# A change to a kernel

A Trainium2 kernel in raw Bass. Each change is traced through the code before it is run; then its result is given, and at the end why.

## The inputs

The reference program's inputs, by name, type and shape:

~~~text
L0_attn_x: float32 [4, 2048, 512]
L0_attn_wq: float32 [512, 512]
L0_attn_wk: float32 [512, 512]
L0_attn_wv: float32 [512, 512]
L0_attn_wo: float32 [512, 512]
L0_ffn_Wq: float32 [512, 512]
L0_ffn_bq: float32 [512]
L0_ffn_Wk: float32 [512, 512]
L0_ffn_bk: float32 [512]
L0_ffn_Wv: float32 [512, 512]
L0_ffn_bv: float32 [512]
L0_ffn_Wp: float32 [512, 512]
L0_ffn_bp: float32 [512]
L0_ffn_Wr: float32 [15, 512]
L0_ffn_br: float32 [15]
L0_ffn_Ws: float32 [2, 512]
L0_ffn_bs: float32 [2]
L0_ffn_temperature: float32 [16, 1, 1]
L0_ffn_query_embedding: float32 [16, 1, 32]
~~~

## The kernel

This version passes the check below. Parts that the changes do not touch are left out, as marked.

~~~python
from contextlib import ExitStack
import concourse.bass as bass
from concourse import mybir
F32 = mybir.dt.float32
F16 = mybir.dt.float16
BF16 = mybir.dt.bfloat16
I32 = mybir.dt.int32
ALU = mybir.AluOpType
ACT = mybir.ActivationFunctionType
AX = mybir.AxisListType
P = 128
B, S, D, H, HD = 4, 2048, 512, 16, 32
HG = P // HD
NG = H // HG
KC = D // P
NIG = B * NG
TT = S // P
NT = B * TT
BT = 4
BN = BT * P
NB = S // BN
QN = 512
NQ = S // QN
NBLK = NIG * NB
W6 = 6 * P
Q_, K_, V_, LQ_, LK_, LV_ = range(6)
NR, NS = 15, 2
NL = NR + NS
# ... lines 29 to 31 left out
NFIN = 5
# ... lines 33 to 44 left out
FIRST, LAST = -NB, NBLK
# ... lines 46 to 49 left out
def prepared(s):
    n = s + NB
    return n if 0 <= n < NBLK else None
def trailing(s):
    p = s + NB - 1
    return p if 0 <= p < NBLK else None
def ended(s):
    return s - 1 if attends(s - 1) else None
# ... lines 58 to 81 stand in the diff
    whi_d, wlo_d = scratch("whi_scratch", [NG, P, 6 * BN]), scratch("wlo_scratch", [NG, P, 6 * BN])
    xhi_d, xlo_d = scratch("xhi_scratch", [NT, P, KC * P]), scratch("xlo_scratch", [NT, P, KC * P])
    ohi_d, olo_d = scratch("ohi_scratch", [NT, P, NG, P]), scratch("olo_scratch", [NT, P, NG, P])
    hhi_d, hlo_d = scratch("hhi_scratch", [NT, P, NG, P]), scratch("hlo_scratch", [NT, P, NG, P])
    rden_d, rdl_d, rq_d = (nc.dram_tensor(name, [HG, BT * P], F32, kind="Internal").ap()
                           for name in ("rden_scratch", "rdl_scratch", "rq_scratch"))
    with ExitStack() as ctx:
# ... lines 89 to 99 left out
        def sb(name, shape, dt=F32):
            off = cursor[0]
            cursor[0] += size(shape, dt)
            return at(name, shape, dt, off)
# ... lines 104 to 109 left out
        bp, bg = sb("bp", [P, D]), sb("bg", [P, NL])
# ... lines 111 to 117 left out
        s_o, s_g, u_o, u_h, u_g = (sb(n, [P, 1]) for n in ("s_o", "s_g", "u_o", "u_h", "u_g"))
# ... lines 119 to 126 left out
        w_hi, w_lo = sb("w_hi", [P, 6, KC, P], F16), sb("w_lo", [P, 6, KC, P], F16)
        x_hi, x_lo = ([sb(f"{n}{i}", [P, BT, KC, P], F16) for i in range(2)] for n in ("x_hi", "x_lo"))
        fin = [sb(f"fin{i}", [P, 2, KC, P], F16) for i in range(NFIN)]
        y = [sb(f"y{i}", [P, D]) for i in range(2)]
# ... lines 131 to 137 stand in the diff
        mrow = sb("mrow", [P, S], F16)
        mone = sb("mone", [P, P], F16)
# ... lines 140 to 148 left out
        hm, rden, rden_c = sb("hm", [P, QN]), sb("rden", [P, QN]), sb("rden_c", [HG * BT, P])
        h_hi, h_lo = sb("h_hi", [P, QN], F16), sb("h_lo", [P, QN], F16)
        qb, sq = sb("qb", [P, BN]), sb("sq", [P, BN])
        rq_c, rq = sb("rq_c", [HG * BT, P]), sb("rq", [P, BN])
# ... lines 153 to 160 left out
        rdl_c, rdl, o1 = sb("rdl_c", [HG * BT, P]), sb("rdl", [P, BN]), sb("o1", [P, BN])
# ... lines 162 to 180 left out
        OUT = 4
        X1, X0, X2 = bank[5], bank[6], bank[7]
# ... lines 183 to 189 left out
        den_out, den_in, rden_out, rden_in, dl_out, dl_in, rdl_out, rdl_in, rq_out, rq_in = (
            sem(n) for n in ("den_out", "den_in", "rden_out", "rden_in", "dl_out", "dl_in", "rdl_out", "rdl_in", "rq_out", "rq_in"))
        settled, pool_const, dve_const, act_const, pool_pow = (
            sem(n) for n in ("settled", "pool_const", "dve_const", "act_const", "pool_pow"))
# ... lines 194 to 202 left out
        k_proj, khi_done, klo_done, ksq_done, kmax_mm, kmax_red = (
            sem(n) for n in ("k_proj", "khi_done", "klo_done", "ksq_done", "kmax_mm", "kmax_red"))
        q_proj, qb_done, ssq_mm, ss_kept, rn_done, rns_done, rq_mm, rq_kept, qs_done, qhi_done, qlo_done = (
            sem(n) for n in ("q_proj", "qb_done", "ssq_mm", "ss_kept", "rn_done", "rns_done", "rq_mm", "rq_kept", "qs_done",
                             "qhi_done", "qlo_done"))
        v_proj, v_kept = sem("v_proj"), sem("v_kept")
        kmx1_ready, bound_turned, bound_dve, flag_ready = (
            sem(n) for n in ("kmx1_ready", "bound_turned", "bound_dve", "flag_ready"))
        ql_proj, kl_proj, ql_part, kl_part, phq_done, phk_done, phk_turned, pk_kept = (
            sem(n) for n in ("ql_proj", "kl_proj", "ql_part", "kl_part", "phq_done", "phk_done", "phk_turned", "pk_kept"))
        scan_done, pz_ready, dl_mm, dl_kept, rdl_done = (sem(n) for n in ("scan_done", "pz_ready", "dl_mm", "dl_kept", "rdl_done"))
        at_done, am_ready, kv_done, kv_kept, state_ready, num_done, num_kept, o1_ready, ohi_done, olo_done = (
            sem(n) for n in ("at_done", "am_ready", "kv_done", "kv_kept", "state_ready", "num_done", "num_kept", "o1_ready", "ohi_done",
                             "olo_done"))
        scan_staged, scan_scored, scan_max, scan_turned, scan_row, scan_dve = (
            sem(n) for n in ("scan_staged", "scan_scored", "scan_max", "scan_turned", "scan_row", "scan_dve"))
        scored, exped, weighted, summed, out_kept, den_done, den_kept, rden_done, hm_done, hhi_done, hlo_done = (
            sem(n) for n in ("scored", "exped", "weighted", "summed", "out_kept", "den_done", "den_kept", "rden_done", "hm_done",
                             "hhi_done", "hlo_done"))
        fin_used, lg_kept, gate_z, gate_exp, gain_ready, f_dve, y_biased, yo_done, y_done = (
            sem(n) for n in ("fin_used", "lg_kept", "gate_z", "gate_exp", "gain_ready", "f_dve", "y_biased", "yo_done", "y_done"))
# ... lines 224 to 234 left out
        def _(sp):
# ... lines 236 to 253 left out
            def load_x(t):
                if t >= 2:
                    sp.wait_ge(x_turned, t - 1)
                sp.dma_start(x_in[t % 2][:], x_d[t // TT, token_rows(t), :]).then_inc(xt_loaded[t % 2], 16)
            def store_x(t):
                sp.wait_ge(xhi_kept, t + 1)
                sp.dma_start(xhi_d[t], xt_hi[t % 2][:].rearrange("p k n -> p (k n)")).then_inc(xt_stored[t % 2], 16)
                sp.wait_ge(xlo_kept, t + 1)
                sp.dma_start(xlo_d[t], xt_lo[t % 2][:].rearrange("p k n -> p (k n)")).then_inc(xt_stored[t % 2], 16)
            def load_block(n):
                first = (n // (NB * NG) * NB + n % NB) * BT
                for i in range(2):
                    sp.wait_ge(xt_stored[i], (first + BT) // 2 * 32)
                if n >= 2:
                    sp.wait_ge(ql_proj, n - 1)
                for tile, src in ((x_hi, xhi_d), (x_lo, xlo_d)):
                    sp.dma_start(tile[n % 2][:].rearrange("p t k n -> p t (k n)"),
                                 src[first:first + BT].rearrange("t p e -> p t e")).then_inc(xb_loaded[n % 2], 16)
            def load_weights(g, *mats):
                for a in mats:
                    sp.dma_start(w_hi[:, a].rearrange("p k n -> p (k n)"), whi_d[g, :, a * BN:(a + 1) * BN]).then_inc(w_loaded[a], 16)
                    sp.dma_start(w_lo[:, a].rearrange("p k n -> p (k n)"), wlo_d[g, :, a * BN:(a + 1) * BN]).then_inc(w_loaded[a], 16)
# ... lines 276 to 278 left out
            def store_o(n):
                sp.wait_ge(ohi_done, n + 1)
                sp.dma_start(ohi_d[block_tiles(n)].rearrange("t p n -> p t n"), o_hi[:].rearrange("p (t n) -> p t n", t=BT)
                             ).then_inc(o_stored, 16)
                sp.wait_ge(olo_done, n + 1)
                sp.dma_start(olo_d[block_tiles(n)].rearrange("t p n -> p t n"), o_lo[:].rearrange("p (t n) -> p t n", t=BT)
                             ).then_inc(o_stored, 16)
            def store_h_hi(m):
                sp.wait_ge(hhi_done, m + 1)
                sp.dma_start(hhi_d[block_tiles(m)].rearrange("t p n -> p t n"), h_hi[:].rearrange("p (t n) -> p t n", t=BT)
                             ).then_inc(h_stored, 16)
            def store_h_lo(m):
                sp.wait_ge(hlo_done, m + 1)
                sp.dma_start(hlo_d[block_tiles(m)].rearrange("t p n -> p t n"), h_lo[:].rearrange("p (t n) -> p t n", t=BT)
                             ).then_inc(h_stored, 16)
# ... lines 294 to 303 left out
            def load_y(t):
                if t >= 2:
                    sp.wait_ge(y_stored[t % 2], t // 2 * 16)
                sp.dma_start(y[t % 2][:], x_d[t // TT, token_rows(t), :]).then_inc(y_loaded[t % 2], 16)
            def store_y(t):
                sp.wait_ge(y_done, t + 1)
                sp.dma_start(out_d[t // TT, token_rows(t), :], y[t % 2][:]).then_inc(y_stored[t % 2], 16)
# ... lines 311 to 325 left out
            def pack(dst, scratch_d, src, out_sem, in_sem, i):
                sp.dma_start(scratch_d, src[::HD, :]).then_inc(out_sem, 16)
                sp.wait_ge(out_sem, (i + 1) * 16)
                sp.dma_start(dst[:], scratch_d.rearrange("h (t n) -> (h t) n", t=BT)).then_inc(in_sem, 16)
            def spread(dst, scratch_d, src, out_sem, in_sem, i, used):
                sp.dma_start(scratch_d.rearrange("h (t n) -> (h t) n", t=BT), src).then_inc(out_sem, 16)
# ... lines 332 to 405 stand in the diff
                sp.wait_ge(xt_stored[i], NT // 2 * 32)
            sp.wait_ge(o_stored, NBLK * 32)
            sp.wait_ge(h_stored, NBLK * 32)
        @block.gpsimd
        def _(pool):
# ... lines 411 to 437 left out
            def add_bias(t):
                pool.wait_ge(y_loaded[t % 2], (t // 2 + 1) * 16)
                g_.tensor_tensor(y[t % 2][:], y[t % 2][:], bp[:], ALU.add).then_inc(y_biased, 1)
            for t in range(TT):
# ... lines 442 to 456 stand in the diff
            s_ = nc.scalar
            act.wait_ge(temp_neg, 1)
            s_.activation(tnt[:], tnt[:], ACT.Exp).then_inc(act_const, 1)
            act.wait_ge(temp_one, 1)
            s_.activation(tnt[:], tnt[:], ACT.Ln).then_inc(act_const, 1)
            for g in range(NG):
                act.wait_ge(wraw_in[g], 16)
                act.wait_ge(n2_done, g)
                s_.activation(wsq[:], w_raw[g][:], ACT.Square).then_inc(wsq_ready, 1)
            act.wait_ge(wop_in, 16)
            act.wait_ge(const_in, N_CONST)
            for i in range(2):
                act.wait_ge(n2_done, NG + i)
                for k in range(2):
                    ins = s_.activation(wsq_flat[:, k * 2 * D:(k + 1) * 2 * D].rearrange("p (a n) -> p a n", a=2),
# ... lines 472 to 506 left out
            def split_q(n):
                g = n // NB % NG
                act.wait_ge(qs_done, n + 1)
                s_.activation(q_hi[n % NRING][:], qb[:], ACT.Identity, bias=c2[:, g:g + 1]).then_inc(qhi_done, 1)
# ... lines 511 to 554 left out
            def keep_out(m):
                act.wait_ge(weighted, (m + 1) * TT)
                act.wait_ge(hlo_done, m)
                s_.activation(hm[:], bank[OUT], ACT.Copy).then_inc(out_kept, 1)
            def keep_den(m):
                act.wait_ge(den_done, m + 1)
                act.wait_ge(hm_done, m)
                s_.activation(rden[:], X2, ACT.Copy).then_inc(den_kept, 1)
            def split_h(m):
                g = m // NB % NG
                act.wait_ge(hm_done, m + 1)
                act.wait_ge(h_stored, m * 32)
                s_.activation(h_hi[:], hm[:], ACT.Identity, bias=bvs[:, g:g + 1]).then_inc(hhi_done, 1)
# ... lines 568 to 582 left out
            def gate_exps(f):
                act.wait_ge(gate_z, f + 1)
                s_.activation(z[:], z[:], ACT.Exp).then_inc(gate_exp, 1)
            def step(s, wide):
                n, p, mp, t = prepared(s), trailing(s), ended(s), norm_tile(s)
                for kt in range(TT):
# ... lines 589 to 616 left out
                    if kt == 8 and n is not None:
                        phi_parts(X0, (kl_proj, n + 1), kl_part, (phq_done, n))
                    if kt == 9 and mp is not None:
                        split_h(mp)
                    if kt == 10 and n is not None:
# ... lines 622 to 644 stand in the diff
                            with act.Fori(0, BT) as j:
                                act.wait_ge(scan_scored, ig * SCANS + h * TT + q * BT + j + 1)
                                act.sem_inc(settled, 1)
                                for i, src in enumerate((q_hi[r], q_lo[r])):
                                    ins = s_.activation(scan_q[rows32(h), i, :], src[rows32(h), bass.ds(j * P, P)], ACT.Copy)
                                ins.then_inc(scan_staged, 1)
                    for s in range(ig * NQ, (ig + 1) * NQ):
                        step(s, True)
                with act.Else():
# ... lines 654 to 661 stand in the diff
            t_ = nc.tensor
            pe.wait_ge(pool_const, POOL_CONST)
            for g in range(NG):
                pe.wait_ge(wsq_ready, g + 1)
                for a in range(2):
                    for k in range(KC):
                        last = t_.matmul(bank[2 * g + a][:, 0:3 * P], ones[:], wsq[:, k, a * 3 * P:(a + 1) * 3 * P],
                                         start=(k == 0), stop=(k == KC - 1))
                last.then_inc(n2_done, 1)
            pe.wait_ge(n2_kept, NG)
            for i in range(2):
                pe.wait_ge(wsq_ready, NG + i + 1)
                for k in range(2):
                    for a in range(2):
                        last = t_.matmul(bank[4 + a], ones[:], wsq_flat[:, (2 * k + a) * D:(2 * k + a + 1) * D],
# ... lines 677 to 716 left out
            def total(m):
                pe.wait_ge(summed, (m + 1) * N_ADDS)
                for h in range(HG):
                    last = t_.matmul(X2[rows32(h), :], ones_v[:], acc[:, h, :], start=True, stop=True)
                last.then_inc(den_done, 1)
# ... lines 722 to 752 left out
            def numerators(p):
                for j in range(BT):
# ... lines 755 to 757 left out
                    for h in range(HG):
                        last = t_.matmul(X1[rows32(h), cols128(j)], vl[:, j, rows32(h)], am[:, h, j, :], start=False, stop=True,
                                         skip_group_check=True)
                last.then_inc(num_done, 1)
            def turn_r(n):
                pe.wait_ge(rns_done, n + 1)
                t_.transpose(X1[0:HG * BT, 0:P], rns[:].rearrange("p h t -> p (h t)"), ident[:]).then_inc(rq_mm, 1)
            def sum_k(n):
                pe.wait_ge(ksq_done, n + 1)
                t_.matmul(X1[0:HG, :], headmask_b[:], ksq[:], start=True, stop=True).then_inc(kmax_mm, 1)
            def turn_phk(n):
                pe.wait_ge(phk_done, n + 1)
# ... lines 770 to 783 stand in the diff
                    pe.wait_ge(fin_loaded[u % NFIN], (u // NFIN + 1) * 32)
                    for k in range(KC):
                        for i, w in ((0, wg_hi), (0, wg_lo), (1, wg_hi)):
                            last = t_.matmul(bk[:, j * NL:(j + 1) * NL], fin[u % NFIN][:, i, k, :], w[:, k, :],
                                             start=(k == 0 and i == 0 and w is wg_hi), stop=(k == KC - 1 and i == 1))
                    last.then_inc(fin_used, 1)
            def score(m, kt, wide):
# ... lines 791 to 794 left out
                for kk, qq in ((kh, qh), (kh, ql), (kl, qh)):
                    for h in range(HG):
                        last = t_.matmul(bank[h], kk[rows32(h), cols128(kt)], qq[rows32(h), :], start=(kk is kh and qq is qh),
# ... lines 798 to 803 left out
            def weigh(m, kt):
                i = m * TT + kt
                pe.wait_ge(exped, 2 * i + 2)
                if kt == 0:
                    pe.wait_ge(out_kept, m)
                for h in range(HG):
                    last = t_.matmul(bank[OUT][rows32(h), :], v[m // NB % 2][:, kt, rows32(h)], prob[i % 3][:, h, :],
                                     start=(kt == 0), stop=(kt == TT - 1))
                last.then_inc(weighted, 1)
            def step(s, wide):
                n, p, mp, t = prepared(s), trailing(s), ended(s), norm_tile(s)
                for kt in range(TT):
# ... lines 816 to 822 left out
                    if kt == 0 and n is not None:
                        pe.wait_ge(dl_kept, n)
                        query(n)
                    if kt == 1:
# ... lines 827 to 834 stand in the diff
                            pe.wait_ge(den_kept, mp + 1)
                        sum_q(n)
                        key(n)
                    if kt == 3 and p is not None:
                        pe.wait_ge(am_ready, 2 * p + 2)
                        pe.wait_ge(dl_kept, p + 1)
# ... lines 841 to 868 left out
                    if kt == 8 and n is not None:
                        project(X0, LK_, n, (2, 3)).then_inc(kl_proj, 1)
                        if n % NB == NB - 1:
                            pe.wait_ge(rq_kept, n + 1)
                            pe.wait_ge(kmx1_ready, n // NB + 1)
                            t_.transpose(X1[0:1, 0:HG], kmx1[:], ident[0:HG, 0:HG]).then_inc(bound_turned, 1)
                    if kt == 9 and n is not None:
                        pe.wait_ge(w_loaded[LQ_], (n // NB + 1) * 32)
# ... lines 877 to 881 left out
                    if kt == 10 and n is not None:
                        project(X2, LQ_, n, (2, 3)).then_inc(ql_proj, 1)
                    if kt == 11:
                        if n is not None:
                            pe.wait_ge(rq_kept, n + 1)
# ... lines 887 to 893 stand in the diff
                    if kt == 12 and out_tile(s) is not None:
                        if n is not None:
                            pe.wait_ge(ql_part, n + 1)
                        if mp is not None:
# ... lines 898 to 903 stand in the diff
                        pe.wait_ge(ql_part, n + 1)
                        if out_tile(s) is not None:
                            pe.wait_ge(yo_done, out_tile(s) + 1)
                        if gate_block(s) is not None:
# ... lines 908 to 917 stand in the diff
                        pe.wait_ge(am_ready, 2 * n + 1)
                        key_query(n, 1)
                        pe.wait_ge(kv_kept, n + 1)
                        if out_tile(s) is not None:
# ... lines 922 to 935 stand in the diff
                        with pe.Fori(0, TT) as r:
                            pe.wait_ge(scan_staged, ig * SCANS + h * TT + r + 2)
                            pe.wait_ge(scan_row, ig * SCANS + h * TT + r + 1)
                            for i in range(4):
                                keys = slice(i * 512, (i + 1) * 512)
                                kh, kl = k_hi[ig % 2], k_lo[ig % 2]
                                for kk, qi in ((kh, 0), (kh, 1), (kl, 0)):
                                    last = t_.matmul(bank[i], scan_q[rows32(h), qi, :], kk[rows32(h), keys],
                                                     start=(kk is kh and qi == 0), stop=(kk is kl))
                            last.then_inc(scan_scored, 1)
                            pe.wait_ge(scan_max, ig * SCANS + h * TT + r + 2)
                            t_.transpose(X1[:, 0:P], scan_m[:], ident[:]).then_inc(scan_turned, 1)
                    pe.wait_ge(scan_row, (ig + 1) * SCANS + 1)
                    for s in range(ig * NQ, (ig + 1) * NQ):
                        step(s, True)
                with pe.Else():
                    pe.sem_inc(scan_scored, SCANS)
# ... lines 953 to 971 stand in the diff
            def linker(sem_):
                count = [0]
                def link(ins):
                    count[0] += 1
                    ins.then_inc(sem_, 1)
# ... lines 977 to 1158 left out
            def split_q(n):
                g = n // NB % NG
                dve.wait_ge(qs_done, n + 1)
                dve.wait_ge(qhi_done, n + 1)
                v_.scalar_tensor_tensor(q_lo[n % NRING][:], qb[:], c2[:, g:g + 1], q_hi[n % NRING][:], ALU.add, ALU.subtract
                                        ).then_inc(qlo_done, 1)
# ... lines 1165 to 1196 left out
            def weigh_z(p):
                dve.wait_ge(phq_done, p + 1)
                v_.tensor_tensor(zc[:], zc[:], phqT[:], ALU.mult).then_inc(pz_ready, 1)
# ... lines 1200 to 1225 left out
            def add_up(m, kt):
                i = m * TT + kt
                dve.wait_ge(exped, 2 * i + 2)
                if kt == 1:
                    dve.wait_ge(den_done, m)
                    v_.tensor_tensor(acc[:], prob[(i - 1) % 3][:], prob[i % 3][:], ALU.add).then_inc(summed, 1)
                else:
                    dve.wait_ge(summed, m * N_ADDS + kt - 1)
                    v_.tensor_tensor(acc[:], acc[:], prob[i % 3][:], ALU.add).then_inc(summed, 1)
            def invert_den(m):
                dve.wait_ge(den_in, (m + 1) * 16)
                v_.reciprocal(rden_c[:], rden_c[:]).then_inc(rden_done, 1)
            def divide_h(m):
                dve.wait_ge(rden_in, (m + 1) * 16)
                dve.wait_ge(out_kept, m + 1)
                v_.tensor_tensor(hm[:], hm[:], rden[:], ALU.mult).then_inc(hm_done, 1)
            def split_h(m):
                g = m // NB % NG
                dve.wait_ge(hhi_done, m + 1)
                dve.wait_ge(h_stored, m * 32)
                v_.scalar_tensor_tensor(h_lo[:], hm[:], bvs[:, g:g + 1], h_hi[:], ALU.add, ALU.subtract).then_inc(hlo_done, 1)
# ... lines 1247 to 1262 stand in the diff
                    ins = v_.max(top8[:, j, :], lg[:, j, 0:NR])
                fl(ins)
                fl(v_.tensor_reduce(smax[:], lg[:, :, NR:NL], AX.X, ALU.max))
                v_.tensor_tensor(z[:, :, 0:NR], lg[:, :, 0:NR], top8[:, :, 0:1].broadcast_to([P, BT, NR]), ALU.subtract)
# ... lines 1267 to 1269 left out
            def gate_gains(f):
# ... lines 1271 to 1275 left out
                fl(v_.tensor_tensor(share[:, :, 0:NS], z[:, :, NR:NL], zrec[:, :, 1:2].broadcast_to([P, BT, NS]), ALU.mult))
                v_.tensor_tensor(share[:, :, 2], share[:, :, 0], share[:, :, 1], ALU.add)
                fl(v_.tensor_tensor(share[:, :, 3], zsum[:, :, 2], zrec[:, :, 0], ALU.mult))
# ... lines 1279 to 1285 stand in the diff
                for kt in range(TT):
                    if kt == 0 and p is not None:
                        mask(p, 1)
                    if kt == 0 and mp is not None:
# ... lines 1290 to 1306 left out
                        phi_k(n)
                    if kt == 10 and n is not None and n % NB == NB - 1 and n < NBLK - 1:
# ... lines 1309 to 1319 stand in the diff
                        mask(n, 0)
                        states(n)
                    if kt == 15 and out_tile(s) is not None:
                        add_h(out_tile(s))
                    if attends(s) and kt >= 2:
                        add_up(s, kt - 1)
# ... lines 1326 to 1333 stand in the diff
                        invert_den(mp)
                    if kt == 6 and n is not None and n % NB == NB - 1:
# ... lines 1336 to 1348 left out
                    if kt == 12 and mp is not None:
                        split_h(mp)
                    if kt == 13 and n is not None:
# ... lines 1352 to 1364 stand in the diff
                            i = ig * SCANS + h * TT + r
                            dve.wait_ge(scan_scored, i + 2)
                            v_.tensor_reduce(rowmax[:], ps[:, 0:4, :], AX.XY, ALU.max).then_inc(scan_dve, 1)
                            dve.wait_ge(scan_dve, i * SCAN_STEPS + 2)
                            v_.tensor_scalar(row32[:], rowmax[:], -1.0 / CROW, shift_c[:, g:g + 1], ALU.mult, ALU.add).then_inc(scan_dve, 1)
# ... lines 1370 to 1375 left out
                            dve.sem_inc(settled, 1)
                            v_.tensor_copy(mrow[h * HD:h * HD + 2, bass.ds(r * P, P)], X1[0:2, 0:P]).then_inc(scan_row, 1)
                with dve.Else():
                    dve.sem_inc(scan_dve, SCAN_STEPS * SCANS)
                    dve.sem_inc(scan_max, SCANS)
# ... lines 1381 to 1393 stand in the diff
    from concourse import mybir as mb
    from concourse.bass_utils import run_bass_kernel_spmd
# ... lines 1396 to 1418 left out
~~~

## The check

Each version is built for the chip and then run in the instruction-level simulator with its race detector on. The run must end, and the outputs must be finite and agree with the reference within bounds. A version can fail by a data race, a semaphore race, a deadlock, NaN or inf, wrong values, a read of memory that it has not written, or a refusal by the build. The simulator fills memory that was never written with NaN and refuses most reads of bytes that still belong to an earlier tile. The race detector takes semaphore waits and drains, with what follows from them, as order. Queue order serves between TensorE's matmuls and transposes, except in the row-tile case below; on another engine it does not order a compute instruction's write after an earlier compute instruction's read, whatever the distance. It also counts as data races, when nothing orders them, two engines on one PSUM bank and 32-partition quadrant, reads included; two matmuls from different row tiles of one tiling mode into one bank and quadrant; and two Pool instructions in which different Q7 cores both read or both write the same 16 partitions, the cores being counted from each operand's start partition. A wait on an engine's compute instruction covers its earlier compute instructions. Most reads of SBUF or PSUM bytes last written under another tensor's name are refused, padding included.

## Change 1, to the kernel above

~~~diff
--- before.py
+++ after.py
@@ -58,24 +58,41 @@
 def norm_tile(s):
     t = TT + s - FIRST
     return t if s >= FIRST and t < NT else None
-N_SPREAD = (B - 1) * NB
+LIGHT = LAST - NB
+LATE = {LIGHT: (4, 8, 12), LIGHT + 1: (4,), LIGHT + 2: (4, 8, 12), LIGHT + 3: (4, 8, 12)}
+N_FIRST = LIGHT - NB * NB
+N_GATED = (B - 1) * NB
+def n_out(s):
+    if s <= LIGHT:
+        return max(s - NB * NB, 0)
+    return N_FIRST + sum(len(LATE[i]) for i in range(LIGHT, min(s, LAST)))
+def out_tiles(s):
+    if LIGHT <= s < LAST:
+        return [(n_out(s) + i, slot) for i, slot in enumerate(LATE[s])]
+    return [(n_out(s), 12)] if n_out(s + 1) > n_out(s) else []
+def out_tile(s):
+    return n_out(s) if s < LIGHT and n_out(s + 1) > n_out(s) else None
 def gate_block(s):
+    if LIGHT + 2 <= s < LAST:
+        return N_GATED + s - LIGHT - 2
     f = (s + 1) // NB - NB
-    return f if (s + 1) % NB == 0 and 0 <= f < N_SPREAD else None
-def out_tile(s):
-    t = s - NB * NB
-    return t if 0 <= t < N_SPREAD * BT else None
+    return f if (s + 1) % NB == 0 and 0 <= f < N_GATED else None
+def gate_slot(s):
+    return 11 if s < LIGHT else 3
+def n_gated(s):
+    return sum(gate_block(i) is not None for i in range(FIRST, min(s, LAST)))
 USES = []
 for s_ in range(FIRST, LAST):
     if gate_block(s_) is not None:
         USES += [("g", gate_block(s_) * BT + j) for j in range(BT)]
-    if out_tile(s_) is not None:
-        USES += [("o", out_tile(s_)), ("h", out_tile(s_))]
-for f_ in range(N_SPREAD, B * NB):
-    USES += [("g", f_ * BT + j) for j in range(BT)]
-    for j_ in range(BT):
-        USES += [("o", f_ * BT + j_), ("h", f_ * BT + j_)]
+    for t_, _ in out_tiles(s_):
+        USES += [("o", t_), ("h", t_)]
+for t_ in range(n_out(LAST), NT):
+    if t_ % BT == 0 and t_ // BT >= n_gated(LAST):
+        USES += [("g", t_ + j) for j in range(BT)]
+    USES += [("o", t_), ("h", t_)]
 USE_AT = {use: i for i, use in enumerate(USES)}
+REST = range(n_out(LAST), NT)
 def build(nc, x_d, w6_d, wop_d, wg_d, bqkv_d, bp_d, bg_d, temp_d, qe_d, out_d):
     def scratch(name, shape):
         return nc.dram_tensor(name, shape, F16, kind="Internal").ap()
@@ -131,7 +148,7 @@
         NZ = NL + TOP
         lg, top8, smax = sb("lg", [P, BT, NL]), sb("top8", [P, BT, 8]), sb("smax", [P, BT, 1])
         z, zsum, zrec = sb("z", [P, BT, NZ]), sb("zsum", [P, BT, 3]), sb("zrec", [P, BT, 2])
-        share, gain, gain_h = sb("share", [P, BT, 4]), sb("gain", [P, BT]), sb("gain_h", [P, BT])
+        share, gain, gain_h = sb("share", [P, BT, 4]), sb("gain", [P, BT]), sb("gain_h", [P, 2, BT])
         ss, rn, rns = sb("ss", [P, BT * HG]), sb("rn", [P, BT * HG]), sb("rns", [P, HG, BT])
         kmx, kmx1, bound4, bound1 = sb("kmx", [HG, NB]), sb("kmx1", [HG, 1]), sb("bound4", [1, HG]), sb("bound1", [1, 1])
         flag = sb("flag", [1, 1], I32)
@@ -332,74 +349,107 @@
                 sp.wait_ge(out_sem, (i + 1) * 16)
                 sp.wait_ge(used, i)
                 sp.dma_start(dst[:], scratch_d.unsqueeze(1).broadcast_to([HG, HD, BT * P])).then_inc(in_sem, 16)
-            for s in range(FIRST, LAST + 1):
-                n, p, mp, t = prepared(s), trailing(s), ended(s), norm_tile(s)
+            for s in range(FIRST, LAST):
+                n, p, mp, t, o, f = prepared(s), trailing(s), ended(s), norm_tile(s), out_tile(s), gate_block(s)
                 more = n is not None and n % NB == NB - 1 and n < NBLK - 1
                 g = (n // NB + 1) % NG if more else None
-                if out_tile(s - 1) is not None:
-                    store_y(out_tile(s - 1))
-                if n is not None and n + 1 < NBLK:
-                    load_block(n + 1)
-                if gate_block(s) is not None:
+                for kt in range(TT):
+                    if kt == 0:
+                        if p is not None:
+                            sp.wait_ge(dl_kept, p + 1)
+                            pack(rdl_c, rdl_d, rdl, dl_out, dl_in, p)
+                        if f is not None:
+                            for j in range(BT):
+                                load_use("g", f * BT + j)
+                        if o is not None:
+                            load_use("o", o)
+                        if more:
+                            sp.wait_ge(q_proj, n + 1)
+                            load_weights(g, Q_)
+                    if kt == 2:
+                        if mp is not None:
+                            sp.wait_ge(den_kept, mp + 1)
+                            pack(rden_c, rden_d, rden, den_out, den_in, mp)
+                        if p is not None:
+                            sp.wait_ge(rdl_done, p + 1)
+                            spread(rdl, rdl_d, rdl_c[:], rdl_out, rdl_in, p, o1_ready)
+                    if kt == 3:
+                        if n_out(s) > n_out(s - 1):
+                            store_y(n_out(s) - 1)
+                        if o is not None:
+                            load_y(o)
+                        if more:
+                            sp.wait_ge(k_proj, n + 1)
+                            load_weights(g, K_)
+                        if n is not None and n + 1 < NBLK:
+                            load_block(n + 1)
+                        if o is not None and f is None:
+                            load_use("h", o)
+                        if t is not None and t + 1 < NT:
+                            load_x(t + 1)
+                    if kt == 5 and mp is not None:
+                        sp.wait_ge(rden_done, mp + 1)
+                        spread(rden, rden_d, rden_c[:], rden_out, rden_in, mp, hm_done)
+                    if kt == 7:
+                        if t is not None:
+                            store_x(t)
+                        if p is not None:
+                            store_o(p)
+                        if more:
+                            sp.wait_ge(v_proj, 2 * n + 2)
+                            load_weights(g, V_, LV_)
+                    if kt == 8:
+                        if n is not None:
+                            sp.wait_ge(rq_kept, n + 1)
+                            spread(rq, rq_d, rq_c[:], rq_out, rq_in, n, qs_done)
+                        if more:
+                            sp.wait_ge(kl_proj, n + 1)
+                            load_weights(g, LK_)
+                    if kt == 11:
+                        if o is not None and f is not None:
+                            load_use("h", o)
+                        if more:
+                            sp.wait_ge(ql_proj, n + 1)
+                            load_weights(g, LQ_)
+                    if kt == 12 and mp is not None:
+                        store_h_hi(mp)
+                        store_h_lo(mp)
+                    if s >= LIGHT:
+                        for to, slot in out_tiles(s):
+                            if kt == slot + 5:
+                                store_y(to)
+                            if kt == slot - 3:
+                                load_y(to)
+                                load_use("o", to)
+                            if kt == slot - 1:
+                                load_use("h", to)
+            r = REST[0]
+            load_y(r)
+            load_use("o", r)
+            load_use("h", r)
+            load_use("o", r + 1)
+            load_use("h", r + 1)
+            store_y(r - 1)
+            load_y(r + 1)
+            load_use("g", r + 2)
+            sp.wait_ge(den_kept, NBLK)
+            pack(rden_c, rden_d, rden, den_out, den_in, NBLK - 1)
+            load_use("g", r + 3)
+            load_use("g", r + 4)
+            sp.wait_ge(rden_done, NBLK)
+            spread(rden, rden_d, rden_c[:], rden_out, rden_in, NBLK - 1, hm_done)
+            load_use("g", r + 5)
+            store_h_hi(NBLK - 1)
+            store_h_lo(NBLK - 1)
+            for t in range(r + 2, NT):
+                if t % BT == 0 and t > r + 2:
                     for j in range(BT):
-                        load_use("g", gate_block(s) * BT + j)
-                if out_tile(s) is not None:
-                    load_y(out_tile(s))
-                if p is not None:
-                    sp.wait_ge(dl_kept, p + 1)
-                    pack(rdl_c, rdl_d, rdl, dl_out, dl_in, p)
-                if out_tile(s) is not None:
-                    load_use("o", out_tile(s))
-                if more:
-                    sp.wait_ge(q_proj, n + 1)
-                    load_weights(g, Q_)
-                if mp is not None:
-                    sp.wait_ge(den_kept, mp + 1)
-                    pack(rden_c, rden_d, rden, den_out, den_in, mp)
-                if p is not None:
-                    sp.wait_ge(rdl_done, p + 1)
-                    spread(rdl, rdl_d, rdl_c[:], rdl_out, rdl_in, p, o1_ready)
-                if out_tile(s) is not None and gate_block(s) is None:
-                    load_use("h", out_tile(s))
-                if t is not None and t + 1 < NT:
-                    load_x(t + 1)
-                if more:
-                    sp.wait_ge(k_proj, n + 1)
-                    load_weights(g, K_)
-                if mp is not None:
-                    sp.wait_ge(rden_done, mp + 1)
-                    spread(rden, rden_d, rden_c[:], rden_out, rden_in, mp, hm_done)
-                if t is not None:
-                    store_x(t)
-                if p is not None:
-                    store_o(p)
-                if more:
-                    sp.wait_ge(v_proj, 2 * n + 2)
-                    load_weights(g, V_, LV_)
-                if n is not None:
-                    sp.wait_ge(rq_kept, n + 1)
-                    spread(rq, rq_d, rq_c[:], rq_out, rq_in, n, qs_done)
-                if more:
-                    sp.wait_ge(kl_proj, n + 1)
-                    load_weights(g, LK_)
-                if out_tile(s) is not None and gate_block(s) is not None:
-                    load_use("h", out_tile(s))
-                if more:
-                    sp.wait_ge(ql_proj, n + 1)
-                    load_weights(g, LQ_)
-                if mp is not None:
-                    store_h_hi(mp)
-                    store_h_lo(mp)
-            for f in range(N_SPREAD, B * NB):
-                for j in range(BT):
-                    load_use("g", f * BT + j)
-                for j in range(BT):
-                    t = f * BT + j
-                    load_use("o", t)
-                    load_use("h", t)
-                    load_y(t)
-                    if t > N_SPREAD * BT:
-                        store_y(t - 1)
+                        load_use("g", t + j)
+                load_use("o", t)
+                load_use("h", t)
+                store_y(t - 2)
+                load_y(t)
+            store_y(NT - 2)
             store_y(NT - 1)
             for i in range(2):
                 sp.wait_ge(y_stored[i], NT // 2 * 16)
@@ -442,15 +492,15 @@
                 rstd_of(t)
             for s in range(FIRST, LAST + 1):
                 n, t = prepared(s), norm_tile(s)
-                if out_tile(s) is not None:
-                    add_bias(out_tile(s))
+                for to, _ in out_tiles(s):
+                    add_bias(to)
                 if t is not None:
                     rstd_of(t)
                 if n is not None:
                     pool.wait_ge(ss_kept, n + 1)
                     pool.wait_ge(rns_done, n)
                     g_.tensor_tensor(rn[:], ss[:], minus_half[:], ALU.pow).then_inc(rn_done, 1)
-            for t in range(N_SPREAD * BT, NT):
+            for t in REST:
                 add_bias(t)
         @block.scalar
         def _(act):
@@ -622,23 +672,24 @@
                         phi_parts(X2, (ql_proj, n + 1), ql_part, (phk_done, n + 1))
                     if kt == 11 and n is not None:
                         keep_pk(n)
-                    if kt == 12:
-                        if n is not None:
-                            split_q(n)
-                        if gate_block(s) is not None:
-                            gate_exps(gate_block(s))
+                    if kt == 12 and n is not None:
+                        split_q(n)
+                    if kt == gate_slot(s) + 1 and gate_block(s) is not None:
+                        gate_exps(gate_block(s))
+                    if kt == 12 and n is not None and n % NB == NB - 1:
+                        act.wait_ge(flag_ready, n // NB + 1)
+                        act.sem_inc(settled, 1)
+                        act.reg_load(wide_reg, flag[0:1, 0:1])
                     if kt == 13 and n is not None:
                         keep_kv(n)
                     if kt == 15 and n is not None:
                         keep_dl(n)
             act.wait_ge(setup_done, 1)
+            wide_reg = act.alloc_register("wide_act")
             for s in range(FIRST, 0):
                 step(s, False)
             for ig in range(NIG):
-                act.wait_ge(flag_ready, ig + 1)
-                act.sem_inc(settled, 1)
-                wide = act.value_load(flag[0:1, 0:1], min_val=0, max_val=1)
-                with act.If(wide):
+                with act.If(wide_reg):
                     for h in range(HG):
                         for q in range(NQ):
                             r = (ig * NQ + q) % NRING
@@ -654,8 +705,10 @@
                     act.sem_inc(scan_staged, SCANS)
                     for s in range(ig * NQ, (ig + 1) * NQ):
                         step(s, False)
-            step(LAST, False)
-            for f in range(N_SPREAD, B * NB):
+            keep_out(NBLK - 1)
+            keep_den(NBLK - 1)
+            split_h(NBLK - 1)
+            for f in range(n_gated(LAST), B * NB):
                 gate_exps(f)
         @block.tensor
         def _(pe):
@@ -770,14 +823,15 @@
                 for j in range(BT):
                     last = t_.transpose(X1[:, cols128(j)], phkT[:, cols128(j)], ident[:])
                 last.then_inc(phk_turned, 1)
-            def branch(dst, use, a):
+            def branch(dst, use, a, ks=range(KC)):
                 u = USE_AT[use]
                 pe.wait_ge(fin_loaded[u % NFIN], (u // NFIN + 1) * 32)
-                for k in range(KC):
+                for k in ks:
                     for i, w in ((0, wop_hi), (0, wop_lo), (1, wop_hi)):
                         last = t_.matmul(dst, fin[u % NFIN][:, i, k, :], w[:, a, k, :], start=(k == 0 and i == 0 and w is wop_hi),
                                          stop=(k == KC - 1 and i == 1))
-                last.then_inc(fin_used, 1)
+                if ks[-1] == KC - 1:
+                    last.then_inc(fin_used, 1)
             def gates(f, bk):
                 for j in range(BT):
                     u = USE_AT["g", f * BT + j]
@@ -827,8 +881,8 @@
                         if p is not None:
                             pe.wait_ge(am_ready, 2 * p + 2)
                         if mp is not None:
-                            if out_tile(s - 1) is not None:
-                                pe.wait_ge(yo_done, out_tile(s - 1) + 1)
+                            pe.wait_ge(yo_done, min(n_out(s), N_FIRST))
+                            pe.wait_ge(lg_kept, n_gated(s))
                             total(mp)
                     if kt == 2 and n is not None:
                         if mp is not None:
@@ -887,7 +941,10 @@
                             if n % NB == NB - 1:
                                 pe.wait_ge(flag_ready, n // NB + 1)
                             turn_phk(n)
-                        if gate_block(s) is not None:
+                            if n % NB == NB - 1:
+                                pe.sem_inc(settled, 1)
+                                pe.reg_load(wide_reg, flag[0:1, 0:1])
+                        if s < LIGHT and gate_block(s) is not None:
                             pe.wait_ge(kl_part, n + 1)
                             pe.wait_ge(crow_ready, min(n // NB + 2, NIG))
                             gates(gate_block(s), X0)
@@ -898,6 +955,19 @@
                             pe.wait_ge(den_kept, mp + 1)
                         pe.wait_ge(yo_done, out_tile(s))
                         branch(X2, ("o", out_tile(s)), 0)
+                    if s >= LIGHT:
+                        if kt == gate_slot(s) and gate_block(s) is not None:
+                            pe.wait_ge(den_kept, mp + 1)
+                            gates(gate_block(s), X2)
+                        for to, slot in out_tiles(s):
+                            if kt in (slot, slot + 1):
+                                pe.wait_ge(yo_done, to)
+                                branch(X0, ("o", to), 0, (0, 1) if kt == slot else (2, 3))
+                            if kt in (slot + 2, slot + 3):
+                                if p is not None:
+                                    pe.wait_ge(num_kept, p + 1)
+                                pe.wait_ge(y_done, to)
+                                branch(X1, ("h", to), 1, (0, 1) if kt == slot + 2 else (2, 3))
                     if kt == 13 and n is not None:
                         key_values(n)
                         pe.wait_ge(phq_done, n + 1)
@@ -908,10 +978,7 @@
                             pe.wait_ge(lg_kept, gate_block(s) + 1)
                         key_query(n, 0)
                     if kt == 14 and out_tile(s) is not None:
-                        if n is not None:
-                            pe.wait_ge(kv_kept, n + 1)
-                        elif p is not None:
-                            pe.wait_ge(num_kept, p + 1)
+                        pe.wait_ge(kv_kept, n + 1)
                         pe.wait_ge(y_done, out_tile(s))
                         branch(X1, ("h", out_tile(s)), 1)
                     if kt == 15 and n is not None:
@@ -922,14 +989,12 @@
                             pe.wait_ge(y_done, out_tile(s) + 1)
                         linear_den(n)
             mean_k(0)
+            wide_reg = pe.alloc_register("wide_pe")
             for s in range(FIRST, 0):
                 step(s, False)
             for ig in range(NIG):
-                pe.wait_ge(flag_ready, ig + 1)
-                pe.sem_inc(settled, 1)
-                wide = pe.value_load(flag[0:1, 0:1], min_val=0, max_val=1)
                 pe.wait_ge(qlo_done, (ig + 1) * NB)
-                with pe.If(wide):
+                with pe.If(wide_reg):
                     pe.wait_ge(exped, ig * NQ * TT * 2)
                     pe.wait_ge(dl_kept, (ig + 1) * NB)
                     for h in range(HG):
@@ -953,19 +1018,19 @@
                     pe.sem_inc(scan_turned, SCANS)
                     for s in range(ig * NQ, (ig + 1) * NQ):
                         step(s, False)
-            step(LAST, False)
-            pe.wait_ge(den_kept, NBLK)
-            pe.wait_ge(y_done, N_SPREAD * BT)
-            pe.wait_ge(am_ready, 2 * NBLK)
-            for f in range(N_SPREAD, B * NB):
-                pe.wait_ge(lg_kept, f)
-                gates(f, X0)
-                for j in range(BT):
-                    t = f * BT + j
-                    pe.wait_ge(yo_done, t)
-                    branch(X2, ("o", t), 0)
-                    pe.wait_ge(y_done, t)
-                    branch(X1, ("h", t), 1)
+            weigh(NBLK - 1, TT - 1)
+            for t in REST:
+                if t % BT == 0 and t // BT >= n_gated(LAST):
+                    pe.wait_ge(den_kept, NBLK)
+                    pe.wait_ge(lg_kept, t // BT)
+                    gates(t // BT, X2)
+                pe.wait_ge(yo_done, t)
+                branch(X0, ("o", t), 0)
+                if t == REST[0]:
+                    pe.wait_ge(lg_kept, n_gated(LAST))
+                    total(NBLK - 1)
+                pe.wait_ge(y_done, t)
+                branch(X1, ("h", t), 1)
         @block.vector
         def _(dve):
             v_ = nc.vector
@@ -1247,16 +1312,16 @@
             def add_o(t):
                 dve.wait_ge(fin_used, USE_AT["o", t] + 1)
                 dve.wait_ge(y_biased, t + 1)
-                v_.scalar_tensor_tensor(y[t % 2][:], X2, u_o[:, 0:1], y[t % 2][:], ALU.mult, ALU.add).then_inc(yo_done, 1)
+                v_.scalar_tensor_tensor(y[t % 2][:], X2 if t < N_FIRST else X0, u_o[:, 0:1], y[t % 2][:], ALU.mult, ALU.add).then_inc(yo_done, 1)
             def add_h(t):
                 dve.wait_ge(fin_used, USE_AT["h", t] + 1)
                 dve.wait_ge(yo_done, t + 1)
-                v_.scalar_tensor_tensor(y[t % 2][:], X1, gain_h[:, t % BT:t % BT + 1], y[t % 2][:], ALU.mult, ALU.add
+                v_.scalar_tensor_tensor(y[t % 2][:], X1, gain_h[:, t // BT % 2, t % BT:t % BT + 1], y[t % 2][:], ALU.mult, ALU.add
                                         ).then_inc(y_done, 1)
             def gate_logits(f):
                 dve.wait_ge(fin_used, USE_AT["g", f * BT + BT - 1] + 1)
                 for j in range(BT):
-                    ins = v_.scalar_tensor_tensor(lg[:, j, :], X0[:, j * NL:(j + 1) * NL], u_g[:, 0:1], bg[:], ALU.mult, ALU.add)
+                    ins = v_.scalar_tensor_tensor(lg[:, j, :], (X0 if f < N_GATED else X2)[:, j * NL:(j + 1) * NL], u_g[:, 0:1], bg[:], ALU.mult, ALU.add)
                 ins.then_inc(lg_kept, 1)
                 dve.wait_ge(lg_kept, f + 1)
                 for j in range(BT):
@@ -1279,7 +1344,7 @@
                 fl(v_.tensor_tensor(share[:, :, 2], share[:, :, 2], share[:, :, 0], ALU.mult))
                 fl(v_.scalar_tensor_tensor(share[:, :, 3], share[:, :, 3], 2.0 * TOP, share[:, :, 1], ALU.mult, ALU.mult))
                 fl(v_.scalar_tensor_tensor(gain[:], share[:, :, 2], 2.0, share[:, :, 3], ALU.mult, ALU.add))
-                v_.tensor_scalar(gain_h[:], gain[:], u_h[:, 0:1], None, ALU.mult).then_inc(gain_ready, 1)
+                v_.tensor_scalar(gain_h[:, f % 2, :], gain[:], u_h[:, 0:1], None, ALU.mult).then_inc(gain_ready, 1)
                 dve.wait_ge(gain_ready, f + 1)
             def step(s):
                 n, p, mp, t = prepared(s), trailing(s), ended(s), norm_tile(s)
@@ -1309,11 +1374,10 @@
                         shift_k(n // NB + 1)
                     if kt == 11 and n is not None:
                         phi_q(n)
-                    if kt == 12:
-                        if gate_block(s) is not None:
-                            gate_logits(gate_block(s))
-                        if n is not None:
-                            weigh_z(n)
+                    if kt == gate_slot(s) + 1 and gate_block(s) is not None:
+                        gate_logits(gate_block(s))
+                    if kt == 12 and n is not None:
+                        weigh_z(n)
                     if kt == 13 and out_tile(s) is not None:
                         add_o(out_tile(s))
                     if kt == 14 and n is not None:
@@ -1326,8 +1390,18 @@
                     if kt == 3:
                         if t is not None:
                             normalise(t)
-                        if gate_block(s - 1) is not None:
-                            gate_gains(gate_block(s - 1))
+                    if kt == gate_slot(s) + 2 and gate_block(s) is not None:
+                        gate_gains(gate_block(s))
+                    if s >= LIGHT:
+                        for to, slot in out_tiles(s):
+                            if kt == slot + 1:
+                                add_o(to)
+                            if kt == slot + 3:
+                                add_h(to)
+                    if kt == 12 and n is not None and n % NB == NB - 1:
+                        dve.wait_ge(flag_ready, n // NB + 1)
+                        dve.sem_inc(settled, 1)
+                        dve.reg_load(wide_reg, flag[0:1, 0:1])
                     if kt == 4 and n is not None:
                         scale_rn(n)
                     if kt == 5 and mp is not None:
@@ -1352,13 +1426,11 @@
                         split_q(n)
             v_.memset(kvm[:], 0.0).then_inc(kvm_cleared, 1)
             shift_k(0)
+            wide_reg = dve.alloc_register("wide_dve")
             for s in range(FIRST, 0):
                 step(s)
             for ig in range(NIG):
-                dve.wait_ge(flag_ready, ig + 1)
-                dve.sem_inc(settled, 1)
-                wide = dve.value_load(flag[0:1, 0:1], min_val=0, max_val=1)
-                with dve.If(wide):
+                with dve.If(wide_reg):
                     g = ig % NG
                     for h in range(HG):
                         with dve.Fori(0, TT) as r:
@@ -1381,13 +1453,21 @@
                     dve.sem_inc(scan_row, SCANS)
                 for s in range(ig * NQ, (ig + 1) * NQ):
                     step(s)
-            step(LAST)
-            for f in range(N_SPREAD, B * NB):
-                gate_logits(f)
-                gate_gains(f)
-                for j in range(BT):
-                    add_o(f * BT + j)
-                    add_h(f * BT + j)
+            add_up(NBLK - 1, TT - 1)
+            r = REST[0]
+            add_o(r)
+            add_h(r)
+            invert_den(NBLK - 1)
+            add_o(r + 1)
+            add_h(r + 1)
+            divide_h(NBLK - 1)
+            split_h(NBLK - 1)
+            for t in range(r + 2, NT):
+                if t % BT == 0:
+                    gate_logits(t // BT)
+                    gate_gains(t // BT)
+                add_o(t)
+                add_h(t)
 def kernel(**inputs):
     import numpy as np
     import concourse.bacc as bacc
~~~

### Trace

1. The hunks, in order.
   - Tables: `LIGHT`, `LATE`, `n_out`, `out_tiles`, `gate_block`, `gate_slot`, `USES` and `REST` are new or rewritten.
   - `gain_h` becomes `[P, 2, BT]`.
   - The SP loop is regrouped by `kt`, with late `load_y`/`store_y`/`load_use` and a new tail (`y`, `y_stored`, `fin`).
   - Pool biases `out_tiles(s)` and `REST`.
   - ACT: the gate slot moves, `wide_reg` is read by `reg_load`, and there is a tail.
   - PE: `branch` can be cut over `ks`; late branches use X0/X1, late gates X2; `total` gets new waits; tail.
   - DVE: X2/X0 selection, `gain_h[:, f % 2]`, `gate_gains` moved, `reg_load`, tail.

2. Numbers. NB=4, NBLK=64, NT=64, LAST=64, so LIGHT=60, N_FIRST=44 and N_GATED=12. `n_out` gives 43 at 59, 44 at 60, 47 at 61, 48 at 62, 51 at 63 and 54 at 64. Late tiles are 44, 45, 46 at s=60 (slots 4, 8, 12); 47 at s=61 (slot 4); 48, 49, 50 at s=62; 51, 52, 53 at s=63. `REST` is 54..63. `gate_block` gives 0..11 at s=15..59, 12 at 62 and 13 at 63; `n_gated(64)`=14, so the tail gates 14 (t=56) and 15 (t=60). Every tile and gate block appears once in `USES`.

3. Is the fin order the same on SP and PE? At s=62 SP loads g48..g51 at kt 0, o48 at kt 1, h48 at kt 3, o49 at kt 5, h49 at kt 7, o50 at kt 9, h50 at kt 11. PE takes the gates at kt 3, o48 at kt 4/5, h48 at 6/7, o49 at 8/9. That is `USES` order. `if ks[-1] == KC - 1` gives one `fin_used` per use, on the second half. In the tail SP loads o54, h54, o55, h55, g56 onward, again PE order. The lines of `load_use` are left out.

4. Are h rows stored before use? Block 12 needs m=60, which ends at s=61 and is stored by `store_h_hi(mp)` at kt 12; tile 48 comes at s=62. Block 13 needs m=61, stored at s=62, used at s=63. Block 14 needs m=62, stored at s=63. Block 15 is loaded after `store_h_hi(NBLK - 1)`. The order holds in the SP program.

5. Does `gain_h` lose a value? At s=63 gate 13 writes index 1 at kt 5, while tile 51 (block 12) reads index 0 at kt 7 and tiles 52 and 53 read index 1. At s=59 gate 11 writes index 1 at kt 13, and tile 43 (block 10) reads index 0 at kt 15. The tail writes index 0 for block 14 after tile 55. The second half closes it.

6. PSUM. From s=60 on `prepared` is None, so the projections are absent. Late o branches write X0 after `pe.wait_ge(yo_done, to)`, h branches write X1 after `num_kept` and `y_done`. Gates at s=62 write X2 after `den_kept`, mp + 1. At s=63 `total(62)` writes X2 after `lg_kept` >= `n_gated(63)` = 13, covering the read of block 12. In the tail `total(63)` waits for 14. Some PE lines at s=60 are left out, so X0's last earlier reader there cannot be seen.

7. The register. Each engine loads `wide_reg` at the last prepared block of a group after its own or an inherited `flag_ready` wait: ACT and DVE wait explicitly, PE waits at kt 11 before `turn_phk`. It is first loaded at s=-1 (n=3), before `If(wide_reg)` for ig=0. Whether the writer of the next flag waits for these loads is in left-out lines.

8. Now the y buffers. `load_y(t)` waits `y_stored[t % 2]` for `t // 2 * 16`; each `store_y` adds 16. There are two store sites in the step loop: `if n_out(s) > n_out(s - 1): store_y(n_out(s) - 1)` at kt 3, and `if kt == slot + 5: store_y(to)`.
   - s=60: kt 3 stores 43; kt 9 stores 44, kt 13 stores 45; 46 has slot + 5 = 17 and is not stored.
   - s=61: kt 3, 47 > 44, stores 46. At kt 9 (slot 4) it stores 47.
   - s=62: kt 3, 48 > 47, so `store_y(48 - 1)` stores 47. Is that a second store of one tile? Slot 4 of s=61 already reached kt 9, so yes.
   - s=63: kt 3 stores 50 (slot 12, unstored). Tail: `store_y(r - 1)` stores 53 (slot 12). Those are single.
   Only tile 47 is stored twice, because the step's last tile sits in slot 4 rather than 12.

9. Does anything order the two stores of tile 47? Both pass `sp.wait_ge(y_done, 48)`, met before the first. Between them SP runs the rest of s=61 and s=62 up to kt 3. The only wait on `y_stored` there is `load_y(48)` at kt 1, on `y_stored[0]` >= 384, the other parity. The other waits include `den_kept`, `hhi_done`, `hlo_done` and fin, none of which is on the first store's semaphore. Both DMAs write the same `out_d` rows. The Trainium skill, on DMA engines, says that two DMAs from the same queue are not ordered in their writes, and that the completion semaphore is the ordering available. So this is likely a write after write in DRAM with no order on any schedule, even though the bytes agree.

10. What follows at s=62 kt 5? `load_y(49)` waits `y_stored[1]` >= 24 * 16 = 384. Tiles 1, 3, ..., 47 give exactly 384 with one store each; with the repeat 400 are issued. The first store alone, or perhaps parts of both, can meet 384. The load then writes y[1] while the second store may still be reading it: a data race on SBUF too. The same wait may be met by different increments, possibly a semaphore race. From there every odd wait is 16 short of what was issued, including the final `NT // 2 * 16` = 512 against 528.

11. Could a deadlock come earlier? Load waits: 45 needs 43 (kt 3 stored, kt 5 load); 46 needs 44, stored at the same kt 9 but earlier in the tile loop; 47 needs 45; 48 needs 46. All are issued before. In the tail DVE runs `add_up(63, 15)` before `add_o(54)`, so `total(63)` has `summed`; `invert_den` follows `add_h(54)`, whose branch PE issues after `total`. No cycle appears.

12. Weighing. The repeated store of tile 47 is certain and comes first: likely two unordered writes of the same `out_d` rows at s=62 kt 3. The overwrite of y[1] and the possibly ambiguous 384 wait follow at kt 5. The forecast is a data race, with a semaphore race as the nearest alternative report.

Verdict before the run: it fails with a data race (chance of passing: 7 in 100).

### Result

The version failed with a semaphore race.

~~~text
SemaphoreRace: The program ends on core 0 but no engine of the core is ordered after these semaphore increments. Wait for each on core 0 before the program ends (a plain Pool drain also waits for Pool's own DMAs):
  semaphore $123 y_stored1: SP (I-4235) (incremented it to 528)
~~~

## Trying a fix

Step 8 found it: tile 47 is stored twice, at s=61 kt 9 and s=62 kt 3. As step 10 counts, `y_stored1` therefore reaches 528 while the last wait asks 512. The kt 3 store must skip tiles already stored at `slot + 5`.

~~~diff
--- before.py
+++ after.py
@@ -375,6 +375,7 @@
                             spread(rdl, rdl_d, rdl_c[:], rdl_out, rdl_in, p, o1_ready)
                     if kt == 3:
-                        if n_out(s) > n_out(s - 1):
-                            store_y(n_out(s) - 1)
+                        for to, slot in out_tiles(s - 1):
+                            if slot + 5 >= TT:
+                                store_y(to)
                         if o is not None:
                             load_y(o)
~~~

Slots 4 and 8 store at kt 9 and kt 13; only slot 12 reaches 17, past the step, and stores at kt 3 of the next one. Tiles 43, 46 and 50 stay there, 47 drops out, and the tail still stores 53. Each parity then gets 32 stores, 512, matching the waits. Every `load_y` still follows the store of t - 2. The remaining risk is a second fault, hidden behind this message, in the late branches or left-out lines. Chance of passing: 81 in 100.

The patched version passed the check.

The run confirms that one store per tile brings the totals to the 512 that the last waits ask; the patched version was not run on a chip. The failing run, which reached the program's end, had reported none of the races in steps 9 and 10. The patch cures the fault and gives up only the surplus transfer. The store at `kt == slot + 5` could have been held back for tile 47 instead, at the price of a later store.

## Why change 1 failed

The rule that decides the case is the message's: every DMA's increment must be ordered before the program ends. A wait for at least 512 does not cover the increment that brings `y_stored1` to 528, and no later wait asks for more.

Before the change, SP stored each tile at one place, the next step's `store_y(out_tile(s - 1))` or the closing loop, so total and last wait agreed.

A chip would be exposed too: the Trainium skill on DMA engines says that only the full increment shows the data landed, and with the repeat the program can end before the last rows of `out_d` have.

The trace in hindsight. The counts in steps 8 and 10 hold. The run refutes "no order on any schedule" in step 9; step 12 went wrong in ranking that race first. No data race was reported, and the run reached the program's end. The message does not say why the checker passed over the two stores of the same rows.

Step 10's claim that `load_y(49)` races with the second store of `y[1]` was also too firm. The Trainium skill says that, within one queue of one engine, an earlier descriptor has finished reading when a later one completes. Both DMAs are issued by SP on the same 128-partition tile, so that order was likely available, and it went unweighed. The semaphore race that step 10 placed at the 384 wait was not reported either.

What was certain from the printed code was the surplus at the end. Step 12 gave a semaphore race, without naming this increment, as "the nearest alternative report" instead of asking which fault needed no assumption about DMA order. The patched version has one store per tile, so it has neither the repeat nor the short waits.

To carry over. When a change adds a second place that issues a store, list every tile's stores over all steps and compare the semaphore's total with the final wait: a surplus leaves the last store unwaited. Within one queue of one DMA engine, a later write comes after an earlier read but is not ordered after an earlier write. Ask which of the two pairs is at hand, whether both DMAs use the same engines, and whether a wait between them, with what follows from it, covers the earlier one, before calling it a data race.
